# A change to a kernel

A Trainium2 kernel in Tile for eight cores. Each change is traced through the code before it is run; then its result is given, and at the end why.

## The inputs

From the reference program:

~~~python
kernel_name = 'mk_vit_tower_d1_tok_img4096_r4_a9e5e8'
~~~

The reference program's inputs, by name, type and shape, before any split over the cores:

~~~text
x: bfloat16 [32, 64, 64, 2]
L0_tok_A_abslog: bfloat16 [64, 64]
L0_tok_A_phase: bfloat16 [64, 64]
L0_attn_Wq: bfloat16 [1024, 4096]
L0_attn_Wk: bfloat16 [1024, 1024]
L0_attn_Wv: bfloat16 [1024, 1024]
L0_attn_Wo: bfloat16 [4096, 1024]
L0_ffn_gate_w: bfloat16 [8, 1024]
L0_ffn_base_w: bfloat16 [1024, 1024]
L0_ffn_base_b: bfloat16 [1024]
L0_ffn_lora_A: bfloat16 [8, 16, 1024]
L0_ffn_lora_B: bfloat16 [8, 1024, 16]
~~~

## The kernel

This version passes the check below.

~~~python
import math
import ml_dtypes
import numpy as np
from concourse import mybir
from concourse.kernels.custom_comms.mesh import (
    tile_mesh_allgather_device,
    tile_mesh_alltoall_device,
)
BF = mybir.dt.bfloat16
F32 = mybir.dt.float32
ALU = mybir.AluOpType
ACT = mybir.ActivationFunctionType
AX = mybir.AxisListType
GROUP = [list(range(8))]
CORES = ("core_a", "core_b", "hbm")
TWO_PI = 2.0 * math.pi
ROUND = 1.5 * 2.0**23
GCLAMP = 80.0
def input_shard_spec():
    return {
        "x": (None, CORES, None, None),
        "L0_tok_A_abslog": (CORES, None),
        "L0_tok_A_phase": (CORES, None),
    }
def _tables():
    p = np.arange(128)
    t = p % 64
    c = {}
    c["ident"] = np.eye(128)
    same = (p[:, None] // 64) == (p[None, :] // 64)
    tri = (t[:, None] <= t[None, :]).astype(np.float64) - (t[:, None] <= 31)
    c["tri"] = np.where(same, tri, 0.0)
    half = np.arange(64)
    inv = 1.0 / 10000.0 ** (2.0 * half / 128)
    fr = t[:, None] * inv[None, :]
    cos, sin = np.cos(fr), np.sin(fr)
    c["cosk"] = np.concatenate([cos, cos], 1)
    c["sink"] = np.concatenate([-sin, sin], 1)
    s = 1.0 / math.sqrt(128.0)
    c["cosq"] = c["cosk"] * s
    c["sinq"] = c["sink"] * s
    col = np.arange(64)
    valid = col[None, :] <= t[:, None]
    c["madd"] = np.tile(np.where(valid, 0.0, -1e30), (1, 4))
    c["m01"] = np.where(valid, 1.0, 0.0)
    c["ones"] = np.full((128, 128), 1.0 / 1024)
    names = ["ident", "tri", "cosk", "sink", "cosq", "sinq", "madd", "m01", "ones"]
    pos, at = {}, 0
    for n in names:
        pos[n] = (at, at + c[n].shape[1])
        at += c[n].shape[1]
    bf = np.concatenate([c[n] for n in names], 1).astype(ml_dtypes.bfloat16)
    mult = np.concatenate([np.arange(128), 128 * np.arange(8), 128 * np.arange(8)])
    off = np.zeros((128, 144))
    lo, hi = slice(0, 64), slice(64, 128)
    off[lo, 0:128], off[hi, 0:128] = 0.25, 0.0
    off[lo, 128:136], off[hi, 128:136] = 0.25, 0.5
    off[lo, 136:144], off[hi, 136:144] = 0.5, 0.75
    f = off.astype(np.float32)
    bd = np.zeros((8, 8, 144))
    for h in range(8):
        bd[h, h] = mult
    return bf, pos, f, bd.reshape(8, 1152).astype(ml_dtypes.bfloat16)
def kernel(tc, ins, outs):
    nc = tc.nc
    out = outs[0]
    bf_np, pos, f_np, bd_np = _tables()
    cb_d = nc.inline_tensor(bf_np, name="cb_table")
    bd_d = nc.inline_tensor(bd_np, name="bd_table")
    cf_d = nc.inline_tensor(f_np, name="cf_table")
    x_d, al_d, ph_d = ins["x"], ins["L0_tok_A_abslog"], ins["L0_tok_A_phase"]
    wq_d, wk_d, wv_d, wo_d = (ins["L0_attn_W" + n] for n in "qkvo")
    gw_d, bw_d, bb_d = ins["L0_ffn_gate_w"], ins["L0_ffn_base_w"], ins["L0_ffn_base_b"]
    la_d, lb_d = ins["L0_ffn_lora_A"], ins["L0_ffn_lora_B"]
    V, S, G, T = nc.vector, nc.scalar, nc.gpsimd, nc.tensor
    def after(inst, *earlier):
        for e in earlier:
            tc.add_manual_dep(
                inst.ins,
                e.ins.name,
                mybir.DependencyInfo(mybir.DependencyClass.NoSync, mybir.DependencyReason.DATA),
                reason="engine order",
            )
        return inst
    with tc.sbuf_pool(name="main", bufs=1) as mp, tc.psum_pool(name="ps", bufs=1) as pp:
        def bank(tag, bufs=1, dt=F32):
            return pp.tile([128, 512 if dt == F32 else 1024], dt, tag=tag, bufs=bufs, name=tag)
        mm_ps = lambda name="mm": bank("mm", 2)
        tr_ps = lambda name="tr": bank("tr", 1, BF)
        sa_ps = lambda name="sa": bank("sa")
        pt_ps = lambda name="pt": bank("pt")
        ot_ps = lambda name="ot": bank("ot")
        ac_ps = lambda name="ac": bank("ac", 2)
        NLE = "natural_log_exp_and_others"
        S.preload_act_table_set(NLE)
        ring = tc.sbuf_pool(name="ring", bufs=5)
        wp = ring.__enter__()
        tokp = tc.sbuf_pool(name="tokp", bufs=1)
        kp = tokp.__enter__()
        NID = 128
        cb = mp.tile([128, bf_np.shape[1]], BF, name="cb")
        al = kp.tile([8, 2, 2, 64], BF, name="al")
        bd = kp.tile([8, 1152], BF, name="bd")
        xs = kp.tile([128, 2, 128], BF, name="xs")
        cf = kp.tile([128, 144], F32, name="cf")
        for w, src in enumerate((al_d, ph_d)):
            nc.sync.dma_start(
                out=al[:, w], in_=src[:, :].unsqueeze(1).broadcast_to([8, 2, 64])
            )
        nc.scalar.dma_start(out=bd[:], in_=bd_d[:, :])
        idt = mp.tile([128, 128], BF, name="idt")
        nc.scalar.dma_start(out=idt[:], in_=cb_d[:, 0:NID])
        nc.sync.dma_start(
            out=xs[:], in_=x_d[:, :, :, :].rearrange("(a c) h n r -> (c h) a (n r)", a=2)
        )
        nc.sync.dma_start(out=cf[:], in_=cf_d[:, :])
        cst = {n: cb[:, a:b] for n, (a, b) in pos.items()}
        ident = idt[:]
        if True:
            def wchunk(src, gate=None, pool=None, tag="w"):
                w = (pool or wp).tile([128, 4096], BF, tag=tag, name=tag)
                v = w[:].rearrange("p (a n) -> p a n", a=src.shape[1])
                if gate is not None:
                    G.tensor_copy(w[0:1, 0:1], gate)
                nc.sync.dma_start(out=v, in_=src)
                return v
            rows = lambda d, n: d[n * 512 : (n + 1) * 512, :].rearrange("(k p) n -> p k n", p=128)
            cols = lambda d, n: d[:, n * 512 : (n + 1) * 512].rearrange("(k p) n -> p k n", p=128)
            bw = [wchunk(rows(bw_d, n)) for n in range(2)]
            nc.sync.dma_start(out=cb[:], in_=cb_d[:, :])
            la = kp.tile([128, 1024], BF, name="la")
            nc.sync.dma_start(out=la[:], in_=la_d[:, :, :].rearrange("e r d -> (e r) d"))
            gw = kp.tile([8, 1024], BF, name="gw")
            nc.sync.dma_start(out=gw[:], in_=gw_d[:, :])
            lb = kp.tile([128, 8, 8, 16], BF, name="lb")
            nc.sync.dma_start(out=lb[:], in_=lb_d[:, :, :].rearrange("e (p k) r -> p e k r", k=8))
            wk = [wchunk(cols(wk_d, 0))]
            lbk = kp.tile([128, 8, 8, 16], BF, name="lbk")
            G.tensor_copy(lbk[:].rearrange("p k e r -> p e k r"), lb[:])
            aps = ot_ps("aps")
            for w in range(2):
                T.matmul(
                    aps[:, 8 * w : 8 * w + 8],
                    lhsT=al[:, w].rearrange("h d n -> h (d n)"),
                    rhs=ident[0:8, 0:8],
                    start=True,
                    stop=True,
                )
            HB = ((0, 3), (3, 6), (6, 8))
            def outer(w, h0, h1, ps):
                T.matmul(
                    ps[:, 0 : (h1 - h0) * 144],
                    lhsT=al[:, w].rearrange("h d n -> h (d n)"),
                    rhs=bd[:, h0 * 144 : h1 * 144],
                    start=True,
                    stop=True,
                )
                return ps[:, 0 : (h1 - h0) * 144].rearrange("p (h k) -> p h k", k=144)
            mag_ps = [outer(0, *HB[i], p) for i, p in enumerate((ac_ps(), ac_ps(), sa_ps()))]
            ang_ps = [outer(1, *HB[i], p) for i, p in enumerate((mm_ps(), mm_ps(), pp.tile([128, 512], F32, tag="tr", name="trf")))]
            ang = kp.tile([128, 8, 144], F32, name="ang")
            rnd = kp.tile([128, 8, 144], F32, name="rnd")
            mag = kp.tile([128, 8, 144], F32, name="mag")
            tab = kp.tile([128, 8, 144], BF, name="tab")
            sm = kp.tile([128, 12, 2, 8], F32, name="sm")
            apt = kp.tile([128, 2, 8], F32, name="apt")
            s3 = lambda k: sm[:, k]
            V.tensor_copy(apt[:], aps[:, 0:16].rearrange("p (w h) -> p w h", w=2))
            V.tensor_scalar(s3(0)[:, 0], apt[:, 1], 1.0 / TWO_PI, 0.25, op0=ALU.mult, op1=ALU.add)
            V.tensor_scalar(s3(0)[:, 1], apt[:, 1], 1.0 / TWO_PI, None, op0=ALU.mult)
            V.tensor_scalar(s3(1), s3(0), ROUND, ROUND, op0=ALU.add, op1=ALU.subtract)
            V.tensor_tensor(s3(0), s3(0), s3(1), op=ALU.subtract)
            eA = kp.tile([128, 8], F32, name="eA")
            exps = [S.activation(eA[:], apt[:, 0], ACT.Exp)]
            for i, (h0, h1) in enumerate(HB):
                exps.append(S.activation(mag[:, h0:h1], mag_ps[i], ACT.Exp))
            sins = [after(S.activation(s3(2), s3(0), ACT.Sin, scale=TWO_PI), *exps)]
            for i, (h0, h1) in enumerate(HB):
                V.scalar_tensor_tensor(
                    ang[:, h0:h1],
                    ang_ps[i],
                    1.0 / TWO_PI,
                    cf[:].unsqueeze(1).broadcast_to([128, h1 - h0, 144]),
                    op0=ALU.mult,
                    op1=ALU.add,
                )
                V.tensor_scalar(rnd[:, h0:h1], ang[:, h0:h1], ROUND, ROUND, op0=ALU.add, op1=ALU.subtract)
                V.tensor_tensor(ang[:, h0:h1], ang[:, h0:h1], rnd[:, h0:h1], op=ALU.subtract)
                sins.append(after(S.activation(rnd[:, h0:h1], ang[:, h0:h1], ACT.Sin, scale=TWO_PI), *exps))
                G.tensor_tensor(tab[:, h0:h1], mag[:, h0:h1], rnd[:, h0:h1], op=ALU.mult)
            nle = after(S.preload_act_table_set(NLE), *sins)
            V.tensor_scalar(s3(3)[:, 1], s3(0)[:, 1], TWO_PI, None, op0=ALU.mult)
            V.tensor_copy(s3(3)[:, 0], apt[:, 0])
            V.tensor_tensor(s3(4), s3(3), s3(3), op=ALU.mult)
            V.tensor_tensor(s3(5)[:, 0], s3(4)[:, 0], s3(4)[:, 1], op=ALU.add)
            V.reciprocal(s3(5)[:, 1], s3(5)[:, 0])
            V.scalar_tensor_tensor(
                s3(6), s3(3), 2.0, s3(5)[:, 1].unsqueeze(1).broadcast_to([128, 2, 8]), op0=ALU.mult, op1=ALU.mult
            )
            b2 = lambda ap: ap.unsqueeze(1).broadcast_to([128, 2, 8])
            V.tensor_tensor(s3(7), s3(2), b2(eA[:]), op=ALU.mult)
            V.tensor_scalar(s3(7)[:, 0], s3(7)[:, 0], -1.0, None, op0=ALU.add)
            V.tensor_tensor(s3(8), s3(7), b2(s3(6)[:, 0]), op=ALU.mult)
            V.tensor_tensor(s3(9), s3(7), b2(s3(6)[:, 1]), op=ALU.mult)
            V.tensor_tensor(s3(10)[:, 0], s3(8)[:, 0], s3(9)[:, 1], op=ALU.add)
            V.tensor_tensor(s3(10)[:, 1], s3(8)[:, 1], s3(9)[:, 0], op=ALU.subtract)
            xd = kp.tile([128, 2, 2, 2, 64], BF, name="xd")
            for r in range(2):
                src = xs[:].rearrange("p a (n r) -> p a r n", r=2)[:, :, r, :]
                G.tensor_copy(xd[:, r], src.unsqueeze(2).broadcast_to([128, 2, 2, 64]))
            cr = bank("pt")
            for r in range(2):
                for a in range(2):
                    k = (2 * r + a) * 128
                    T.matmul(
                        cr[:, k : k + 128],
                        lhsT=xd[:, r, a].rearrange("p d n -> p (d n)"),
                        rhs=ident,
                        start=True,
                        stop=True,
                    )
            crs = kp.tile([128, 2, 8, 32], BF, name="crs")
            for r in range(2):
                S.copy(crs[:, r], cr[:, 256 * r : 256 * r + 256].rearrange("p (c h) -> p h c", h=8))
            pq = kp.tile([128, 3, 8, 2, 8], F32, name="pq")
            pab = kp.tile([128, 2, 8, 8], BF, name="pab")
            w1 = kp.tile([128, 8, 8, 32], BF, name="w1")
            w2 = kp.tile([128, 8, 8, 32], BF, name="w2")
            send = kp.tile([128, 8, 256], BF, name="send")
            sv = send[:].rearrange("p s (h j c) -> p h j s c", h=8, j=8)
            for i, (h0, h1) in enumerate(HB):
                n = h1 - h0
                t2 = tab[:, h0:h1, 128:144].rearrange("p h (w j) -> p h w j", w=2)
                dd = lambda k: s3(10)[:, k, h0:h1].unsqueeze(2).broadcast_to([128, n, 16]).rearrange("p h (w j) -> p h w j", w=2)
                V.tensor_tensor(pq[:, 0, h0:h1], t2, dd(0), op=ALU.mult)
                V.tensor_tensor(pq[:, 1, h0:h1], t2, dd(1), op=ALU.mult)
                V.tensor_tensor(pab[:, 0, h0:h1], pq[:, 0, h0:h1, 0], pq[:, 1, h0:h1, 1], op=ALU.add)
                V.tensor_tensor(pab[:, 1, h0:h1], pq[:, 0, h0:h1, 1], pq[:, 1, h0:h1, 0], op=ALU.subtract)
                for k, dst in ((0, w1), (1, w2)):
                    eng = G if i == 2 and k == 1 else V
                    eng.tensor_tensor(
                        dst[:, h0:h1],
                        crs[:, k, h0:h1].unsqueeze(2).broadcast_to([128, n, 8, 32]),
                        pab[:, k, h0:h1].unsqueeze(3).broadcast_to([128, n, 8, 32]),
                        op=ALU.mult,
                    )
            for q in range(4):
                hp = mm_ps("hp")
                for k in range(2):
                    h = 2 * q + k
                    o = hp[:, 256 * k : 256 * k + 256]
                    for i, w in enumerate((w1, w2)):
                        T.matmul(o, lhsT=tab[:, h, 0:128], rhs=w[:, h].rearrange("p j c -> p (j c)"), start=i == 0, stop=i == 1)
                    i4 = o.rearrange("p (j s c) -> p j s c", j=8, s=8)
                    (V.tensor_copy if k == 0 else S.copy)(sv[:, h], i4)
            rec = mp.tile([128, 8, 256], BF, name="rec")
            tile_mesh_alltoall_device(tc, rec[:], send[:], replica_groups=GROUP)
            rv = rec[:].rearrange("p r (h j c) -> p (r h) j c", h=8, j=8)
            rj = rec[:].rearrange("p r (h j c) -> p j (r h) c", h=8, j=8)
            stat = sa_ps("stat")
            mu, e2 = stat[:, 0:256], stat[:, 256:512]
            v3 = lambda ap: ap.rearrange("p (h c) -> p h c", c=4)
            sq = kp.tile([128, 8, 256], BF, name="sq")
            hT = mp.tile([128, 8, 4, 64], BF, name="hT")
            xT = mp.tile([128, 8, 4, 64], BF, name="xT")
            epst = mp.tile([128, 1], F32, name="epst")
            V.memset(epst[:], 1e-5)
            sqv = sq[:].rearrange("p r (h j c) -> p j (r h) c", h=8, j=8)
            S.square(sq[:, 0:3], rec[:, 0:3])
            V.tensor_tensor(sq[:, 3:8], rec[:, 3:8], rec[:, 3:8], op=ALU.mult)
            for j in range(8):
                T.matmul(v3(mu), lhsT=cst["ones"], rhs=rj[:, j], start=j == 0, stop=j == 7)
            for j in range(8):
                T.matmul(v3(e2), lhsT=cst["ones"], rhs=sqv[:, j], start=j == 0, stop=j == 7)
            mus = kp.tile([128, 2, 256], F32, name="mus")
            rstd = kp.tile([128, 256], F32, name="rstd")
            S.copy(mus[:, 0], mu)
            hc = kp.tile([128, 8, 4, 64], BF, name="hc")
            V.tensor_tensor(mus[:, 1], mus[:, 0], mus[:, 0], op=ALU.mult)
            V.tensor_tensor(mus[:, 1], e2, mus[:, 1], op=ALU.subtract)
            V.tensor_scalar(mus[:, 1], mus[:, 1], 0.0, None, op0=ALU.max)
            after(S.activation(rstd[:], mus[:, 1], ACT.Ln, bias=epst[:]), nle)
            rsb = kp.tile([128, 4, 64], BF, name="rsb")
            S.activation(rsb[:].rearrange("p c h -> p h c"), v3(rstd[:]), ACT.Exp, scale=-0.5)
            for tt in range(2):
                cs = slice(2 * tt, 2 * tt + 2)
                for j in range(0, 8, 4):
                    V.tensor_tensor(
                        hc[:, j : j + 4, cs, :].rearrange("p j c h -> p j h c"),
                        rj[:, j : j + 4, :, cs],
                        v3(mus[:, 0])[:, :, cs].unsqueeze(1).broadcast_to([128, 4, 64, 2]),
                        op=ALU.subtract,
                    )
                for j in range(0, 8, 4):
                    V.tensor_tensor(
                        xT[:, j : j + 4, cs, :],
                        hc[:, j : j + 4, cs, :],
                        rsb[:, cs, :].unsqueeze(1).broadcast_to([128, 4, 2, 64]),
                        op=ALU.mult,
                    )
            wt_ps = lambda: pp.tile([128, 1024], BF, tag="ac", bufs=2, name="wt")
            baseT = mp.tile([128, 8, 1024], BF, name="baseT")
            for i in range(2):
                for j in range(0, 8, 2):
                    t = wt_ps()
                    for k in range(2):
                        for o in range(4):
                            T.transpose(
                                t[:, (4 * k + o) * 128 : (4 * k + o) * 128 + 128],
                                bw[i][:, o, (j + k) * 128 : (j + k) * 128 + 128],
                                ident,
                            )
                    S.copy(baseT[:, j : j + 2, 512 * i : 512 * i + 512], t[:].rearrange("p (j o) -> p j o", j=2))
            laT = mp.tile([128, 8, 136], BF, name="laT")
            t = wt_ps()
            for j in range(8):
                T.transpose(t[:, j * 128 : j * 128 + 128], la[:, j * 128 : j * 128 + 128], ident)
            S.copy(laT[:, :, 0:128], t[:].rearrange("p (j e) -> p j e", j=8))
            t = wt_ps()
            for j in range(8):
                T.transpose(t[:, j * 8 : j * 8 + 8], gw[:, j * 128 : j * 128 + 128], ident[0:8, 0:8])
            S.copy(laT[:, :, 128:136], t[:, 0:64].rearrange("p (j e) -> p j e", j=8))
            lbT = mp.tile([128, 1024], BF, name="lbT")
            t = wt_ps()
            for j in range(8):
                T.transpose(t[:, j * 128 : j * 128 + 128], lbk[:, j].rearrange("p e r -> p (e r)"), ident)
            S.copy(lbT[:].rearrange("p (d k) -> p k d", k=8), t[:].rearrange("p (k d) -> p k d", k=8))
            xl = lambda j, tt: xT[:, j, 2 * tt : 2 * tt + 2, :].rearrange("p c h -> p (c h)")
            gate = rec[0:1, 0, 0:1]
            bias = mp.tile([128, 1024], BF, name="bias")
            wv = [wchunk(cols(wv_d, 0), gate)]
            nc.sync.dma_start(out=bias[:], in_=bb_d[:].unsqueeze(0).broadcast_to([128, 1024]))
            for j in range(8):
                G.tensor_copy(hT[:, j].rearrange("p c h -> p h c"), rj[:, j])
            tokp.__exit__(None, None, None)
            wop = tc.sbuf_pool(name="wop", bufs=1, reuse_waits="tile")
            wo_pool = wop.__enter__()
            workp = tc.sbuf_pool(name="workp", bufs=1, reuse_waits="tile")
            kw = workp.__enter__()
            def proj(ps, w, tt):
                for j in range(8):
                    T.matmul(ps[:], lhsT=xl(j, tt), rhs=w[:, j, :], start=j == 0, stop=j == 7)
            def bc(ap, n):
                return ap.unsqueeze(1).broadcast_to([128, n, 128])
            def rope(dst, src, cos, sin, tmp, eng):
                V.tensor_tensor(dst, src, bc(cos, 4), op=ALU.mult)
                V.tensor_tensor(
                    tmp.rearrange("p h (w d) -> p h w d", w=2),
                    src.rearrange("p h (w d) -> p h w d", w=2)[:, :, ::-1, :],
                    sin.rearrange("p (w d) -> p w d", w=2).unsqueeze(1).broadcast_to([128, 4, 2, 64]),
                    op=ALU.mult,
                )
                eng.tensor_tensor(dst, dst, tmp, op=ALU.add)
            def work(shape, dt, name, bufs=2):
                return kw.tile(shape, dt, tag=name, bufs=bufs, name=name)
            Vn = mp.tile([128, 2, 1024], BF, name="Vn")
            kT = mp.tile([128, 8, 2, 2, 128], BF, name="kT")
            eG = mp.tile([128, 2, 1024], BF, name="eG")
            b4 = lambda ap, n: ap.unsqueeze(2).broadcast_to([128, 4, n])
            def feature_softmax(ps):
                qb = work([128, 4, 128], BF, "qb", 4)
                S.copy(qb[:].rearrange("p h d -> p (h d)"), ps[:])
                nm = work([128, 4], F32, "nm", 4)
                Z = work([128, 4], F32, "Z", 4)
                rZ = work([128, 4], F32, "rZ", 4)
                E = work([128, 4, 128], BF, "E", 3)
                V.tensor_reduce(nm[:], qb[:], axis=AX.X, op=ALU.max, negate=True)
                for h in range(4):
                    S.activation(E[:, h, :], qb[:, h, :], ACT.Exp, bias=nm[:, h : h + 1], accum_out=Z[:, h : h + 1])
                V.reciprocal(rZ[:], Z[:])
                G.tensor_tensor(E[:], E[:], b4(rZ[:], 128), op=ALU.mult)
                return qb, E
            def keys(n, tr):
                for tt in range(2):
                    ps = mm_ps("kps")
                    proj(ps, wk[n], tt)
                    kb, E = feature_softmax(ps)
                    kb2 = kb[:].rearrange("p h d -> p (h d)")
                    kf = work([128, 512], F32, "kf", 1)
                    na = work([128, 512], F32, "na", 1)
                    S.activation(na[:], kb2, ACT.Abs)
                    S.activation(na[:], na[:], ACT.Exp, scale=-1.0)
                    S.activation(kf[:], na[:], ACT.Ln, bias=1.0)
                    gg = work([128, 512], BF, "gg", 1)
                    V.scalar_tensor_tensor(gg[:], kb2, 0.0, kf[:], op0=ALU.min, op1=ALU.subtract)
                    gp = sa_ps("gp")
                    T.matmul(gp[:], lhsT=cst["tri"], rhs=gg[:], start=True, stop=True)
                    gc = work([128, 512], F32, "gc", 1)
                    V.tensor_scalar(gc[:], gp[:], GCLAMP * 16, -GCLAMP * 16, op0=ALU.min, op1=ALU.max)
                    S.activation(eG[:, tt, n * 512 : n * 512 + 512], gc[:], ACT.Exp, scale=1.0 / 16)
                    en = work([128, 4, 128], BF, "en", 1)
                    S.activation(en[:].rearrange("p h d -> p (h d)"), gc[:], ACT.Exp, scale=-1.0 / 16)
                    kt = work([128, 8, 128], BF, "qr", 3)
                    tmp = work([128, 4, 128], BF, "tmp", 2)
                    V.tensor_tensor(kt[:, 4:8, :], E[:], en[:], op=ALU.mult)
                    rope(kt[:, 0:4, :], kb[:], cst["cosk"], cst["sink"], tmp[:], G)
                    t = tr()
                    for h in range(8):
                        T.transpose(t[:, h * 128 : h * 128 + 128], kt[:, h, :], ident)
                    V.tensor_copy(
                        kT[:, 4 * n : 4 * n + 4, :, tt, :],
                        t[:].rearrange("p (w h s) -> p h w s", w=2, h=4),
                    )
            def values(n):
                for tt in range(2):
                    ps = mm_ps("vps")
                    proj(ps, wv[n], tt)
                    S.copy(Vn[:, tt, n * 512 : n * 512 + 512], ps[:])
            keys(0, wt_ps)
            values(0)
            oT = mp.tile([128, 32, 2, 64], BF, name="oT")
            wo = []
            acc0 = [ac_ps(), ac_ps()]
            def resid(acc, tt):
                for n in range(2):
                    for j in range(4):
                        T.matmul(
                            acc[n][:, j * 128 : j * 128 + 128],
                            lhsT=hT[:, 4 * n + j, 2 * tt : 2 * tt + 2, :].rearrange("p c h -> p (c h)"),
                            rhs=ident,
                            start=j == 0,
                            stop=False,
                            skip_group_check=True,
                        )
            def outproj(acc, o, g):
                for k in range(4):
                    for n in range(2):
                        T.matmul(
                            acc[n][:],
                            lhsT=o[:, k].rearrange("p c t -> p (c t)"),
                            rhs=wo[g][:, k, n * 512 : n * 512 + 512],
                            start=False,
                            stop=g == 7 and k == 3,
                            skip_group_check=True,
                        )
            resid(acc0, 0)
            for g in range(8):
                if g == 2:
                    keys(1, tr_ps)
                    values(1)
                wq = wchunk(cols(wq_d, g), gate if g < 3 else None)
                if g == 0:
                    wk.append(wchunk(cols(wk_d, 1), gate))
                    wv.append(wchunk(cols(wv_d, 1), gate))
                wo.append(wchunk(rows(wo_d, g), gate if g < 2 else None, wo_pool, "wo%d" % g))
                for tt in range(2):
                    ps = mm_ps("qps")
                    proj(ps, wq, tt)
                    qb, E = feature_softmax(ps)
                    qr = work([128, 8, 128], BF, "qr", 3)
                    tmp = work([128, 4, 128], BF, "tmp", 2)
                    V.tensor_tensor(
                        qr[:, 4:8, :], E[:], bc(eG[:, tt, g * 128 : g * 128 + 128], 4), op=ALU.mult
                    )
                    rope(qr[:, 0:4, :], qb[:], cst["cosq"], cst["sinq"], tmp[:], G)
                    t = tr_ps()
                    for h in range(8):
                        T.transpose(t[:, h * 128 : h * 128 + 128], qr[:, h, :], ident)
                    qT = work([128, 2, 2, 4, 64], BF, "qT", 2)
                    t5 = t[:].rearrange("p (w h c s) -> p w c h s", w=2, h=4, c=2)
                    for w in range(2):
                        V.tensor_copy(qT[:, w], t5[:, w])
                    sa = sa_ps()
                    T.matmul(sa[:, 0:256], lhsT=ident, rhs=cst["madd"], start=True, stop=False, skip_group_check=True)
                    for w in range(2):
                        for c in range(2):
                            for pr in range(2):
                                k = w * 256 + (pr * 2 + c) * 64
                                T.matmul(
                                    sa[:, k : k + 64],
                                    lhsT=qT[:, w, c, 2 * pr : 2 * pr + 2, :].rearrange("p h s -> p (h s)"),
                                    rhs=kT[:, g, w, tt, 64 * c : 64 * c + 64],
                                    start=False,
                                    stop=True,
                                    skip_group_check=True,
                                )
                    s4 = sa[:, 0:256].rearrange("p (k s) -> p k s", k=4)
                    a4 = sa[:, 256:512].rearrange("p (k s) -> p k s", k=4)
                    ns = work([128, 4], F32, "ns", 4)
                    Zs = work([128, 4], F32, "Zs", 4)
                    rs = work([128, 4], F32, "rs", 4)
                    P = work([128, 4, 64], BF, "P", 2)
                    M = work([128, 4, 64], BF, "M", 2)
                    V.tensor_reduce(ns[:], s4, axis=AX.X, op=ALU.max, negate=True)
                    for k in range(4):
                        S.activation(P[:, k, :], s4[:, k, :], ACT.Exp, bias=ns[:, k : k + 1], accum_out=Zs[:, k : k + 1])
                    V.scalar_tensor_tensor(
                        M[:], a4, 3e38, cst["m01"].unsqueeze(1).broadcast_to([128, 4, 64]), op0=ALU.min, op1=ALU.mult
                    )
                    V.reciprocal(rs[:], Zs[:])
                    G.tensor_tensor(P[:], P[:], b4(rs[:], 64), op=ALU.mult)
                    V.tensor_tensor(M[:], M[:], P[:], op=ALU.add)
                    ot = [ot_ps()[:, 0:256], pt_ps()[:]]
                    pt = ot[1][:, 0:128].bitcast(BF)
                    ot[1] = ot[1][:, 256:512]
                    for pr in range(2):
                        T.transpose(
                            pt[:, pr * 128 : pr * 128 + 128], M[:, 2 * pr : 2 * pr + 2].rearrange("p c s -> p (c s)"), ident
                        )
                    MT = work([128, 256], BF, "MT", 2)
                    V.tensor_copy(MT[:], pt)
                    for c in range(2):
                        T.matmul(
                            ot[c],
                            lhsT=Vn[64 * c : 64 * c + 64, tt, g * 128 : g * 128 + 128],
                            rhs=MT[64 * c : 64 * c + 64, :],
                            start=True,
                            stop=True,
                        )
                    ov = work([128, 4, 2, 64], BF, "ov", 3)[:] if tt == 0 else oT[:, 4 * g : 4 * g + 4]
                    for c in range(2):
                        S.mul(ov[:, :, c, :], ot[c].rearrange("p (h t) -> p h t", h=4), 0.5)
                    if tt == 0:
                        outproj(acc0, ov, g)
            workp.__exit__(None, None, None)
            workp = tc.sbuf_pool(name="workf", bufs=1, reuse_waits="tile")
            kw = workp.__enter__()
            h2 = kw.tile([128, 2, 1024], F32, name="h2")
            x2T = kw.tile([128, 2, 8, 128], BF, name="x2T")
            for tt in range(2):
                if tt == 0:
                    acc = acc0
                else:
                    acc = [mm_ps(), mm_ps()]
                    resid(acc, 1)
                    for g in range(8):
                        outproj(acc, oT[:, 4 * g : 4 * g + 4], g)
                st = work([128, 2, 6], F32, "st", 2)
                for n in range(2):
                    V.bn_stats(st[:, n, :], acc[n][:])
                mv = work([128, 2], F32, "mv", 2)
                V.bn_aggr(mv[:], st[:])
                rs2 = work([128, 2], F32, "rs2", 2)
                S.activation(rs2[:, 0:1], mv[:, 1:2], ACT.Ln, bias=epst[:])
                S.activation(rs2[:, 0:1], rs2[:, 0:1], ACT.Exp, scale=-0.5)
                x2 = work([128, 1024], BF, "x2", 2)
                for n in range(2):
                    V.tensor_scalar(
                        x2[:, n * 512 : n * 512 + 512], acc[n][:], mv[:, 0:1], rs2[:, 0:1], op0=ALU.subtract, op1=ALU.mult
                    )
                    V.tensor_tensor(
                        h2[:, tt, n * 512 : n * 512 + 512], acc[n][:], bias[:, n * 512 : n * 512 + 512], op=ALU.add
                    )
                t = tr_ps()
                for j in range(8):
                    T.transpose(t[:, j * 128 : j * 128 + 128], x2[:, j * 128 : j * 128 + 128], ident)
                S.copy(x2T[:, tt].rearrange("p j t -> p (j t)"), t[:])
                lw = ot_ps("lw")
                for j in range(8):
                    T.matmul(lw[:, 0:136], lhsT=x2T[:, tt, j, :], rhs=laT[:, j, :], start=j == 0, stop=j == 7)
                lg = work([128, 8], F32, "lg", 2)
                V.tensor_copy(lg[:], lw[:, 128:136])
                m8 = work([128, 8], F32, "m8", 2)
                V.max(m8[:], lg[:])
                sel = work([128, 8], F32, "sel", 2)
                V.tensor_scalar(sel[:], lg[:], m8[:, 1:2], None, op0=ALU.is_ge)
                nmx = work([128, 2], F32, "nmx", 2)
                V.tensor_scalar(nmx[:, 0:1], m8[:, 0:1], -1.0, None, op0=ALU.mult)
                ex = work([128, 8], F32, "ex", 2)
                S.activation(ex[:], lg[:], ACT.Exp, bias=nmx[:, 0:1])
                wz = work([128, 8], F32, "wz", 2)
                V.tensor_tensor(wz[:], ex[:], sel[:], op=ALU.mult)
                V.reduce_sum(nmx[:, 1:2], wz[:], axis=AX.X)
                V.reciprocal(nmx[:, 0:1], nmx[:, 1:2])
                V.tensor_scalar(wz[:], wz[:], nmx[:, 0:1], 2.0, op0=ALU.mult, op1=ALU.mult)
                low = work([128, 8, 16], BF, "low", 2)
                V.tensor_tensor(
                    low[:], lw[:, 0:128].rearrange("p (e r) -> p e r", e=8), wz[:].unsqueeze(2).broadcast_to([128, 8, 16]), op=ALU.mult
                )
                t = pt_ps()[:].bitcast(BF)
                T.transpose(t[:, 0:128], low[:].rearrange("p e r -> p (e r)"), ident)
                lowT = work([128, 128], BF, "lowT", 2)
                V.tensor_copy(lowT[:], t[:, 0:128])
                fo = work([128, 1024], BF, "fo", 2)
                acc = [ac_ps(), ac_ps()] if tt == 0 else [mm_ps(), mm_ps()]
                for n in range(2):
                    for j in range(8):
                        T.matmul(
                            acc[n][:], lhsT=x2T[:, tt, j, :], rhs=baseT[:, j, n * 512 : n * 512 + 512], start=j == 0, stop=False
                        )
                    T.matmul(acc[n][:], lhsT=lowT[:], rhs=lbT[:, n * 512 : n * 512 + 512], start=False, stop=True)
                    V.tensor_tensor(
                        fo[:, n * 512 : n * 512 + 512], acc[n][:], h2[:, tt, n * 512 : n * 512 + 512], op=ALU.add
                    )
                for n in range(2):
                    every = wp.tile([128, 8, 512], BF, tag="w", name="every")
                    tile_mesh_allgather_device(
                        tc, every[:], fo[:, n * 512 : n * 512 + 512], "R p f -> S p R f", replica_groups=GROUP
                    )
                    nc.sync.dma_start(
                        out=out[:, :, n * 512 : n * 512 + 512].rearrange("(r t c) h d -> t (c h) r d", r=8, t=2)[tt],
                        in_=every[:],
                    )
        workp.__exit__(None, None, None)
        wop.__exit__(None, None, None)
        ring.__exit__(None, None, None)
~~~

## The check

Each version is built for the chip and then run in the instruction-level simulator with its race detector on. The run must end, and the outputs must be finite and agree with the reference within bounds. A version can fail by a data race, a semaphore race, a deadlock, NaN or inf, wrong values, a read of memory that it has not written, or a refusal by the build. The simulator fills memory that was never written with NaN and refuses most reads of bytes that still belong to an earlier tile. Tile gives a tile its slot at its first write; tiles of one tag take their slots in the order in which the code first writes them, while other ready work may be reordered; a deadlock over slots is found when the kernel is built.

## Change 1, to the kernel above

~~~diff
--- before.py
+++ after.py
@@ -2,10 +2,9 @@
 import ml_dtypes
 import numpy as np
 from concourse import mybir
-from concourse.kernels.custom_comms.mesh import (
-    tile_mesh_allgather_device,
-    tile_mesh_alltoall_device,
-)
+from concourse.kernels.custom_comms.mesh import tile_mesh_alltoall_device
+from concourse.kernels.custom_comms.operand import get_peer_info
+from concourse.libnrt import PhysicalAddress, logical_to_physical_core_id
 BF = mybir.dt.bfloat16
 F32 = mybir.dt.float32
 ALU = mybir.AluOpType
@@ -327,9 +326,11 @@
             S.copy(lbT[:].rearrange("p (d k) -> p k d", k=8), t[:].rearrange("p (k d) -> p k d", k=8))
             xl = lambda j, tt: xT[:, j, 2 * tt : 2 * tt + 2, :].rearrange("p c h -> p (c h)")
             gate = rec[0:1, 0, 0:1]
-            bias = mp.tile([128, 1024], BF, name="bias")
+            bias = mp.tile([1, 1024], BF, name="bias")
+            one = mp.tile([1, 128], BF, name="one")
+            V.memset(one[:], 1.0)
             wv = [wchunk(cols(wv_d, 0), gate)]
-            nc.sync.dma_start(out=bias[:], in_=bb_d[:].unsqueeze(0).broadcast_to([128, 1024]))
+            nc.sync.dma_start(out=bias[:], in_=bb_d[:].unsqueeze(0))
             for j in range(8):
                 G.tensor_copy(hT[:, j].rearrange("p c h -> p h c"), rj[:, j])
             tokp.__exit__(None, None, None)
@@ -515,8 +516,8 @@
             workp.__exit__(None, None, None)
             workp = tc.sbuf_pool(name="workf", bufs=1, reuse_waits="tile")
             kw = workp.__enter__()
-            h2 = kw.tile([128, 2, 1024], F32, name="h2")
             x2T = kw.tile([128, 2, 8, 128], BF, name="x2T")
+            fos, pieces = [], [(tt, n) for tt in range(2) for n in range(2)]
             for tt in range(2):
                 if tt == 0:
                     acc = acc0
@@ -534,17 +535,24 @@
                 S.activation(rs2[:, 0:1], mv[:, 1:2], ACT.Ln, bias=epst[:])
                 S.activation(rs2[:, 0:1], rs2[:, 0:1], ACT.Exp, scale=-0.5)
                 x2 = work([128, 1024], BF, "x2", 2)
+                V.scalar_tensor_tensor(rs2[:, 1:2], mv[:, 0:1], -1.0, rs2[:, 0:1], op0=ALU.mult, op1=ALU.mult)
+                V.tensor_scalar(x2[:, 0:512], acc[0][:], mv[:, 0:1], rs2[:, 0:1], op0=ALU.subtract, op1=ALU.mult)
+                S.activation(x2[:, 512:1024], acc[1][:], ACT.Identity, scale=rs2[:, 0:1], bias=rs2[:, 1:2])
                 for n in range(2):
-                    V.tensor_scalar(
-                        x2[:, n * 512 : n * 512 + 512], acc[n][:], mv[:, 0:1], rs2[:, 0:1], op0=ALU.subtract, op1=ALU.mult
-                    )
-                    V.tensor_tensor(
-                        h2[:, tt, n * 512 : n * 512 + 512], acc[n][:], bias[:, n * 512 : n * 512 + 512], op=ALU.add
+                    T.matmul(
+                        acc[n][:],
+                        lhsT=one[:],
+                        rhs=bias[:, n * 512 : n * 512 + 512],
+                        start=False,
+                        stop=False,
+                        skip_group_check=True,
                     )
                 t = tr_ps()
                 for j in range(8):
                     T.transpose(t[:, j * 128 : j * 128 + 128], x2[:, j * 128 : j * 128 + 128], ident)
-                S.copy(x2T[:, tt].rearrange("p j t -> p (j t)"), t[:])
+                xf = x2T[:, tt].rearrange("p j t -> p (j t)")
+                V.tensor_copy(xf[:, 0:512], t[:, 0:512])
+                S.copy(xf[:, 512:1024], t[:, 512:1024])
                 lw = ot_ps("lw")
                 for j in range(8):
                     T.matmul(lw[:, 0:136], lhsT=x2T[:, tt, j, :], rhs=laT[:, j, :], start=j == 0, stop=j == 7)
@@ -572,25 +580,55 @@
                 lowT = work([128, 128], BF, "lowT", 2)
                 V.tensor_copy(lowT[:], t[:, 0:128])
                 fo = work([128, 1024], BF, "fo", 2)
-                acc = [ac_ps(), ac_ps()] if tt == 0 else [mm_ps(), mm_ps()]
+                fos.append(fo)
                 for n in range(2):
                     for j in range(8):
                         T.matmul(
-                            acc[n][:], lhsT=x2T[:, tt, j, :], rhs=baseT[:, j, n * 512 : n * 512 + 512], start=j == 0, stop=False
+                            acc[n][:],
+                            lhsT=x2T[:, tt, j, :],
+                            rhs=baseT[:, j, n * 512 : n * 512 + 512],
+                            start=False,
+                            stop=False,
+                            skip_group_check=True,
                         )
-                    T.matmul(acc[n][:], lhsT=lowT[:], rhs=lbT[:, n * 512 : n * 512 + 512], start=False, stop=True)
-                    V.tensor_tensor(
-                        fo[:, n * 512 : n * 512 + 512], acc[n][:], h2[:, tt, n * 512 : n * 512 + 512], op=ALU.add
-                    )
                 for n in range(2):
-                    every = wp.tile([128, 8, 512], BF, tag="w", name="every")
-                    tile_mesh_allgather_device(
-                        tc, every[:], fo[:, n * 512 : n * 512 + 512], "R p f -> S p R f", replica_groups=GROUP
-                    )
-                    nc.sync.dma_start(
-                        out=out[:, :, n * 512 : n * 512 + 512].rearrange("(r t c) h d -> t (c h) r d", r=8, t=2)[tt],
-                        in_=every[:],
-                    )
+                    T.matmul(
+                        acc[n][:],
+                        lhsT=lowT[:],
+                        rhs=lbT[:, n * 512 : n * 512 + 512],
+                        start=False,
+                        stop=True,
+                        skip_group_check=True,
+                    )
+                    o, i = fo[:, n * 512 : n * 512 + 512], acc[n][:]
+                    (V.tensor_copy(o, i) if n == 0 else S.copy(o, i))
+            every = [wp.tile([128, 8, 512], BF, tag="w", name="every") for _ in pieces]
+            with tc.collective(replica_groups=GROUP, shared_outs=[e[:] for e in every], sems=len(pieces)) as cc:
+                for arm in tc.SwitchCoreId([mybir.EngineType.Pool, mybir.EngineType.SP]):
+                    rank = arm.logical % 8
+                    base = arm.logical - rank
+                    at = lambda r: PhysicalAddress.from_phys(
+                        logical_to_physical_core_id(base + r, arm.node_id_4), node_id=arm.node_id_4
+                    )
+                    to = get_peer_info(arm.pa, at(0))
+                    for (tt, n), e, sem in zip(pieces, every, cc.sems):
+                        cc.remote_dma(
+                            e[:, rank, :],
+                            fos[tt][:, n * 512 : n * 512 + 512],
+                            remote_sem=sem,
+                            pid=to.peer_pid,
+                            routing_id=to.peer_routing_id,
+                            dma_engine_mask=to.peer_dma_mask,
+                        )
+                    if rank == 0:
+                        total = sum(get_peer_info(at(r), at(0)).peer_dma_mask.bit_count() for r in range(8))
+                        for e, sem in zip(every, cc.sems):
+                            cc.wait_inc(sem, total, acquire=[e[:]])
+                        for (tt, n), e in zip(pieces, every):
+                            nc.sync.dma_start(
+                                out=out[:, :, n * 512 : n * 512 + 512].rearrange("(r t c) h d -> t (c h) r d", r=8, t=2)[tt],
+                                in_=e[:],
+                            )
         workp.__exit__(None, None, None)
         wop.__exit__(None, None, None)
         ring.__exit__(None, None, None)
~~~

### Trace

1. The diff, in order.
 - Imports: `tile_mesh_allgather_device` goes; `get_peer_info`, `PhysicalAddress` and `logical_to_physical_core_id` come in.
 - `bias` shrinks from [128,1024] to [1,1024] bf16. A new `one` [1,128] bf16 is memset to 1.0 on VectorE. The bias DMA reads one row.
 - `h2` (8192 B per partition) goes. `fos` and `pieces` (four (tt, n) pairs) are Python lists.
 - `rs2[:, 1:2]` receives -mean·rstd. `x2[:, 512:1024]` moves to ScalarE. A K=1 matmul adds the bias to `acc[n]`.
 - The copy of `t` to `x2T` is split between VectorE and ScalarE.
 - The FFN accumulates into the same `acc`; no new ac or mm pair is taken. `fo` is a plain copy of `acc[n]`.
 - Four gathers become one collective with four `every` tiles (tag "w"), four semaphores and sends to rank 0. Only rank 0 waits and stores to `out`.

2. Bias operand. `lhsT=one[:]` is [1,128] and `rhs=bias[:, n*512:n*512+512]` is [1,512], so the product is [128,512], one full bank. Each element is 1.0·bias[col]: for n=0 columns 0..511, for n=1 columns 512..1023. `V.memset(one[:], 1.0)` and the bias DMA write these bytes long before the tail, and both tiles sit in `mp`, which stays open. Both operands start at partition 0. Closed.

3. Do the accumulation bits survive? `resid` issues start=True only at j=0, into columns 0:128 of a bank. The Trainium skill's page on PSUM says this clears the bits of the whole 2 KiB bank over the quadrants written. The matmuls at j=1..3 then overwrite their columns and set bits, so all 512 columns are set. `outproj` adds for g=0..7, k=0..3, the last with stop=True. The PSUM page says `last_mm` has no observable effect, and that a synchronised read of a partial sum is allowed. VectorE and ScalarE reads do not change bits. The bias matmul with start=False therefore adds onto h + attention. All later matmuls into `acc[n]` also have start=False, with `skip_group_check=True`. Closed.

4. Does the bias leak into the normalisation? In code order `bn_stats` reads `acc[n]`, then `V.tensor_scalar` reads `acc[0]` and `S.activation` reads `acc[1]`; the bias matmul writes after that. Tile records write-after-read on the PSUM tile, so the matmul waits. x2 is taken from the unbiased sum, as before. For the ScalarE half, scale·in + bias is rstd·acc - mean·rstd, equal to (acc - mean)·rstd. `rs2[:, 0:1]` is written by the Exp before the `scalar_tensor_tensor` reads it. Before, `rs2[:, 1:2]` was unused. Closed by the algebra.

5. The sum. Old: fo = (base + lora) + (acc + bias). New: acc + bias, then eight base matmuls (j=0..7), then `lowT`·`lbT` with stop=True, then a copy to bf16. The terms are the same, in fp32, rounded once at `fo`. No double residual is added, because `h2` is gone together with its add. Closed.

6. PSUM collisions. `x2` halves read different banks (acc[0] by VectorE, acc[1] by ScalarE). `t = tr_ps()` is [128,1024] bf16, 2048 B, one bank; `V.tensor_copy(xf[:, 0:512], t[:, 0:512])` and `S.copy(xf[:, 512:1024], t[:, 512:1024])` read that same bank. Unordered, two reads would collide by the PSUM page. Tile serialises any same-bank pair of two engines within one tensor, and this is one tensor. At the end `V.tensor_copy` reads acc[0] and `S.copy` acc[1]: separate banks. The TensorE writes for acc[1] that may overlap the read of acc[0] also go to another bank. Closed.

7. Row tiles. The K=1 matmul sits in row group 0; the following base matmuls use K=128 over all row groups, which include it. They are not disjoint row tiles, and the TensorE page says MATMULs start and complete in program order. Closed.

8. PSUM slots. acc0 holds both "ac" slots from `resid(acc0, 0)` through `fo` of tt=0; the only other ac users, `wt_ps`, come earlier in code. For tt=1 `[mm_ps(), mm_ps()]` takes both mm slots after the last `qps`, and no later mm tile follows. `tr`, `ot` and `pt` are single tiles whose readers do not need a later tile of the same tag. No slot cycle.

9. SBUF. `main` gains 256 B, about 62.5 KB in all; ring is 40960 B, wop 65536 B, workp about 34.6 KB: about 203.6 KB against about 212,800 B usable, more than 9 KB spare. `fo` has bufs=2 and two tiles, so `fos[0]` and `fos[1]` both live until the sends. Closed.

10. `every` slots. Four tiles of tag "w" are alive together; the ring has 5. The earlier holders are `wq` chunks whose readers are the q projections, none dependent on the collective. A fifth is never requested. Can a peer write core 0's slot while core 0 still reads a `wq` there? All four tiles are declared in `shared_outs`, which hands them to the collective's ready signals; the body of `tc.collective` is left out.

11. Sends. Rank r issues for each of 4 pieces `cc.remote_dma(e[:, rank, :], fos[tt][:, n*512 : n*512+512], remote_sem=sem, ...)`. Shapes: [128,512] onto [128,512]. Rank 0 fills column block 0, rank 3 block 3, rank 7 block 7; together 8·512 columns, the whole of `every`, without overlap. `peer_dma_mask` comes from `get_peer_info(arm.pa, at(0))`.

12. Semaphores. Each piece has its own semaphore, so one piece's increments cannot meet another's wait. The wait value is the sum over r=0..7 of `get_peer_info(at(r), at(0)).peer_dma_mask.bit_count()`, the same source and destination pairs that the senders use, self included. The DMA page says each participating engine posts its own increment after its data, so the count of mask bits is the natural full count. How `remote_dma` posts is left out. `acquire=[e[:]]` then orders the read by the store.

13. Deadlock? Every arm issues all its sends before any `wait_inc`, and only rank 0 waits. Sends depend on `fos`, which do not depend on `every`. Rank 0 sends to itself in the same loop, ahead of `wait_inc`. No cycle.

14. The store. For (tt, n), `out[...].rearrange("(r t c) h d -> t (c h) r d", r=8, t=2)[tt]` gets `e[:]` as [128,8,512], the expression used before. The four pieces cover both tt and both halves: every row and column of `out`. The engine is `nc.sync`, and SP is in the `SwitchCoreId` list.

15. Is `out` on ranks 1 to 7 missed? Those cores no longer write it, where each core did before. The printed lines do not say whether all eight copies are compared or only core 0's; if all are, seven would be unwritten. Nothing printed shortens `out` per core, and rank 0 holds the complete array. This remains the main doubt.

16. Forecast. The arithmetic, bits, banks, slots and counts all close. The riskiest new access is the remote write into rank 0's `every`, closed by `cc.wait_inc(sem, total, acquire=[e[:]])` with matching masks. The open point is the output on other cores. A pass is expected, with reservation.

Verdict before the run: it passes the check (chance of passing: 66 in 100).

### Result

The version passed the check.

## Why change 1 passed

A near version read memory that it had not written, or went out of bounds:

~~~text
concourse.bass_interp.WorkerFailure: Worker process crashed during simulation: 2 (exit code 1)
Worker 2 raised RuntimeError: Attempt to read data for sbuf tensor every_2233 (id: 377) accessed memory that's potentially conflicting with
- w_1197 (line 120, id: 195)
~~~

From that version to this one:

~~~diff
--- before.py
+++ after.py
@@ -605,5 +605,5 @@
             every = [wp.tile([128, 8, 512], BF, tag="w", name="every") for _ in pieces]
             with tc.collective(replica_groups=GROUP, shared_outs=[e[:] for e in every], sems=len(pieces)) as cc:
-                for arm in tc.SwitchCoreId([mybir.EngineType.Pool]):
+                for arm in tc.SwitchCoreId([mybir.EngineType.Pool, mybir.EngineType.SP]):
                     rank = arm.logical % 8
                     base = arm.logical - rank
@@ -625,9 +625,9 @@
                         for e, sem in zip(every, cc.sems):
                             cc.wait_inc(sem, total, acquire=[e[:]])
-            for (tt, n), e in zip(pieces, every):
-                nc.sync.dma_start(
-                    out=out[:, :, n * 512 : n * 512 + 512].rearrange("(r t c) h d -> t (c h) r d", r=8, t=2)[tt],
-                    in_=e[:],
-                )
+                        for (tt, n), e in zip(pieces, every):
+                            nc.sync.dma_start(
+                                out=out[:, :, n * 512 : n * 512 + 512].rearrange("(r t c) h d -> t (c h) r d", r=8, t=2)[tt],
+                                in_=e[:],
+                            )
         workp.__exit__(None, None, None)
         wop.__exit__(None, None, None)
~~~

The riskiest place is the store of `every`. Only rank 0's `every` is filled: all cores push with `pid=to.peer_pid` towards `at(0)`, and the arrival is declared only under `if rank == 0:` by `cc.wait_inc(sem, total, acquire=[e[:]])`. That call holds no engine; it makes this core's later accesses of `e` wait for the count. The passing version issues `nc.sync.dma_start(... in_=e[:])` inside that same arm, so only the core that receives the data reads it, after its count.

In the near version the store loop stood after the switch, so every core executed it. Worker 2, whose own `every` no peer writes, read `every_2233` while its bytes still belonged to `w_1197`, an earlier tile of tag "w"; the simulator refused. The message names that pair. Moving the loop into the arm, with `mybir.EngineType.SP` added to the switch because the store is issued on `nc.sync`, removes the read on ranks 1 to 7.

The deciding rule, that bytes of an earlier tile may not be read, is the simulator's, shown by the message; who fills `every` comes from the code.

The added arithmetic also holds: bias joins each `acc[n]` after the `bn_stats` and `x2` reads of that same tile, and start=False adds onto set bits.

On a chip. No chip run of this version is shown, and a pass in the simulator leaves that open.

The trace in hindsight. The forecast was right. Steps 11, 12 and 14 decide it: all sends go to rank 0 and the acquire orders its store; step 15 notes that the other ranks no longer store, but not that a store there would read unfilled bytes, the near version's fault.

Step 13's "only rank 0 waits" holds for the arms' `wait_inc`; that call executes nothing by itself.

Step 9's totals, "about 203.6 KB", were not itemised tile by tile there; the build settles the fit.

Steps 10 and 12 rest on left-out lines (the ready signals, how `remote_dma` posts); the pass supports both in the simulator only. Step 15's doubt about `out` on the other cores is settled for this check. Step 8 is wrong in one detail: `wt_ps` is not the only other user of tag "ac", since `mag_ps` also takes two `ac_ps()` tiles; those come earlier in the code too, so its conclusion stands.

To carry over. When a gather becomes sends to one core, check that each read of the receiving tile runs only on the core that is sent the data, in the arm that declares its `wait_inc` with that tile in `acquire=`.
